# A change to a kernel

A Trainium2 kernel in raw Bass. Each change is traced through the code before it is run; then its result is given, and at the end why.

## The inputs

From the reference program:

~~~python
kernel_name = 'mk_gnn_preln_d4_gnn_r32_9aa2c1'
~~~

The reference program's inputs, by name, type and shape:

~~~text
x: float32 [3125, 256]
src: int32 [50000]
dst: int32 [50000]
edge_attr_5: float32 [50000, 5]
edge_weight: float32 [50000]
L0_gnn_edge_rep: float32 [6250, 256]
L0_gnn_W1: float32 [512, 256]
L0_gnn_g1: float32 [256]
L0_gnn_b1: float32 [256]
L0_gnn_W2a: float32 [256, 512]
L0_gnn_g2a: float32 [512]
L0_gnn_b2a: float32 [512]
L0_gnn_W2b: float32 [512, 256]
L0_gnn_g2b: float32 [256]
L0_gnn_b2b: float32 [256]
L0_gnn_epsilon: float32 []
L1_gnn_lin0_w: float32 [256, 256]
L1_gnn_lin0_b: float32 [256]
L1_gnn_conv_w: float32 [3, 256, 256]
L2_gnn_weight: float32 [256, 256]
L2_gnn_attn_l: float32 [4, 64]
L2_gnn_attn_r: float32 [4, 64]
L3_gnn_W1: float32 [256, 256]
L3_gnn_b1: float32 [256]
L3_gnn_W2: float32 [256, 256]
L3_gnn_b2: float32 [256]
L3_gnn_wa1: float32 [256]
L3_gnn_ba1: float32 [1]
L3_gnn_wa2: float32 [256]
L3_gnn_ba2: float32 [1]
~~~

## The kernel

This version passes the check below. Parts that the changes do not touch are left out, as marked.

~~~python
from contextlib import ExitStack
import concourse.bass as bass
from concourse import mybir
# ... lines 4 to 9 stand in the diff
N = 3125
E = 50000
H = 256
NT = -(-N // P)
NP = NT * P
LAST = N - (NT - 1) * P
BLK = 448
NB = -(-N // BLK)
LD = NB * BLK
JH = H // P
# ... lines 20 to 23 left out
PER = -(-E // P)
# ... lines 25 to 28 left out
SPARE = NP * LD
MROWS = NP + P
COPIES = 3
HEADS = 4
OC = H // HEADS
XW = H + 2 * HEADS
GROUPS = ((0, 4), (4, 3))
RING = 3
RINGW = 4 * BLK
ALPHA = 0.9
VECS = (("g2a", 4), ("b2a", 4), ("g2b", 2), ("b2b", 2), ("lin0_b", 2), ("ab1", 2), ("wa1", 2))
V0 = {name: sum(n for _, n in VECS[:k]) for k, (name, _) in enumerate(VECS)}
LOADS = 6 + len(VECS) + 3
WP2 = 4
WTAIL = (CH - NHALF * WP2) // (2 * HALF)
assert WTAIL * 2 * HALF + NHALF * WP2 == CH
# ... lines 45 to 50 stand in the diff
    return chain_per(j % COPIES) * i + j // COPIES
def chain_total(c):
    return chain_per(c) * ITER
class Signal:
    def __init__(self, sem):
        self.sem, self.n, self.extra = sem, 0, 0
    def on(self, ins, by=1):
        ins.then_inc(self.sem, by)
        self.n += by
        return self.n + self.extra
def wait(eng, sem, value):
    if isinstance(value, int) and value <= 0:
        return
    eng.wait_ge(sem, value)
def loop(eng, count, body, signals=()):
# ... lines 66 to 68 left out
    with eng.Fori(1, count) as i:
# ... lines 70 to 72 left out
    for s in signals:
        assert s.n == start[s] + 2 * per[s]
        s.extra = 0
        s.n = start[s] + per[s] * count
def psum_plan():
    tg = [(j, g) for j in range(JH) for g in range(-(-NT // 4))]
    pairs = [(g,) for g in range(-(-NT // 2))]
    dense = [(b0, j, b) for b0, nb in GROUPS for j in range(JH) for b in range(b0, b0 + nb)]
# ... lines 81 to 96 left out
    for li in range(3):
# ... lines 98 to 108 left out
def gnn_kernel(nc, x, src, dst, edge_weight, edge_rep, W1, g1, b1, W2a, g2a, b2a, W2b, g2b, b2b,
# ... lines 110 to 112 left out
    number = {(s, k): g for g, (s, k, _) in enumerate(plan)}
    nth, seen = [], {"A": 0, "V": 0}
    for _, _, who in plan:
        seen[who] += 1
        nth.append(seen[who])
    with ExitStack() as ctx:
        def sb(name, shape, dt=F32):
            return ctx.enter_context(nc.sbuf_tensor(name, shape, dt))
        def sem(name):
            return ctx.enter_context(nc.semaphore(name))
# ... lines 123 to 125 left out
        tab_p = nc.dram_tensor("tab_p", (NP, H), F32).ap()
        tab_q = nc.dram_tensor("tab_q", (NP, H), F32).ap()
        zbuf = nc.dram_tensor("zbuf", (P, CH, H), F32).ap()
        msum = [nc.dram_tensor(f"msum{c}", (MROWS, H), F32).ap() for c in range(COPIES)]
        tab_x = nc.dram_tensor("tab_x", (NP, XW), F32).ap()
        tab_l = nc.dram_tensor("tab_l", (NP, HEADS), F32).ap()
# ... lines 132 to 138 stand in the diff
                n *= d
            v = reg[:, at:at + n]
            if len(dims) == 1:
                return v
            if len(dims) == 2:
                return v.rearrange("p (a b) -> p a b", a=dims[0])
            return v.rearrange("p (a b c) -> p a b c", a=dims[0], b=dims[1])
        RA, RB, RC, RD, RE, RF = (k * W_ for k in range(6))
# ... lines 147 to 153 stand in the diff
        gq = view(at, 2 * HALF, H); at += 2 * HALF * H
        zz = view(at, 2 * HALF, 2 * H); at += 4 * HALF * H
        table = view(at, TC, FIELDS); at += TC * FIELDS
        midx = view(at, TC).bitcast(I32); at += TC
        g1row = view(at, H); at += H
        b1row = view(at, H); at += H
        arow = view(at, H); at += H
        brow = view(at, H); at += H
        assert at <= 6 * W_
        zin = view(RD, 2 * HALF, H)
        mo = view(RD + 2 * HALF * H, 2 * HALF, H)
        p_nat, er_nat, erT = view(RD, NT, H), view(RE, NT, H), view(RF, JH, NP)
        mean_row = view(RE + TC, H)
        tmp_i = view(RE, TC).bitcast(I32)
        zeros = ring_t[:, 0:LD]
        raw_src = ring_t[:, LD:LD + PER].bitcast(I32)
        raw_dst = ring_t[:, LD + PER:LD + 2 * PER].bitcast(I32)
        raw_w = ring_t[:, LD + 2 * PER:LD + 3 * PER]
        at = LD + 3 * PER
        eqm = [ring_t[:, at + k * P:at + (k + 1) * P] for k in range(HALF)]
        eqd = [ring_t[:, at + k * P:at + (k + 1) * P] for k in range(2)]; at += 2 * P
        eqp = [ring_t[:, at + k * P:at + (k + 1) * P] for k in range(2)]; at += 2 * P
        low = [ring_t[:, at + k * P:at + (k + 1) * P] for k in range(2)]; at += 2 * P
# ... lines 177 to 183 stand in the diff
        att = [view(RD + k * RINGW, RINGW) for k in range(2)]
        xj_tmp, oT = view(RD, NT, H), view(RC, JH, NP)
# ... lines 186 to 191 stand in the diff
        w31 = sb("w31", [P, JH, H])
        w32 = sb("w32", [P, JH, H])
        attn = w1[:, 0:2, :]
        attn_tmp = w1[:, 2:4, :]
        ab2row, wa2row = w2b[:, 0, :], w2b[:, 1, :]
# ... lines 197 to 208 left out
        high = sb("high", [P, 2, NT])
# ... lines 210 to 221 left out
        dinv = sb("dinv", [P, NT])
        a2 = sb("a2", [P, NT])
# ... lines 224 to 229 left out
        ps = [ctx.enter_context(nc.psum_tensor(f"ps{k}", [P, 512], F32)) for k in range(8)]
# ... lines 231 to 244 left out
        filled, drained_v, drained_a = sem("filled"), sem("drained_v"), sem("drained_a")
        drained = {"V": drained_v, "A": drained_a}
# ... lines 247 to 257 left out
        z_loaded = [sem(f"z_loaded{h}") for h in range(2)]
        affine, relu_done, m_rows, m_eq, m_sum, m_out, m_prep = (
            sem("affine"), sem("relu_done"), sem("m_rows"), sem("m_eq"), sem("m_sum"), sem("m_out"), sem("m_prep"))
# ... lines 261 to 269 stand in the diff
        exp_in, exp_out = sem("exp_in"), sem("exp_out")
        late_rows, xi_ready, xj_ready, out_t, out_ready, stored = (
            sem("late_rows"), sem("xi_ready"), sem("xj_ready"), sem("out_t"), sem("out_ready"), sem("stored"))
        row_free, tail0 = sem("row_free"), sem("tail0")
        def nat(d, rows=NP):
            return d[0:(NT - 1) * P].rearrange("(t p) c -> p t c", p=P)
        def bcast(v, n):
            return v.unsqueeze(2).to_broadcast([v.shape[0], v.shape[1], n])
        def empty_bank(eng, g, also=()):
            eng.wait_ge(filled, g + 1)
            return ps[g % 8]
        def tiles_of(key, per):
            return range(key[-1] * per, min(NT, key[-1] * per + per))
        dense_last = {}
        passes = ["agg0", "agg10", "agg11", "agg12", "agg3"]
        for pi, name in enumerate(passes):
            for gi, (b0, nb) in enumerate(GROUPS):
                dense_last[pi, gi] = number[name, (b0, JH - 1, b0 + nb - 1)]
        def tile_seq(pi, gi, t):
            return (pi * 2 + gi) * NT + t
        def uses_before(q):
# ... lines 291 to 302 stand in the diff
            sp.wait_ge(memset_done, 1)
            for dst_t, dram, s in ((x_nat, x, x_loaded), (er_nat, edge_rep[0:N], er_loaded)):
# ... lines 305 to 307 left out
                if s is x_loaded:
# ... lines 309 to 313 left out
            def zero_matrix(m, done):
                rows = m[0:SPARE].rearrange("(t p c) o -> p t (c o)", p=P, c=LD)
                for t in range(NT):
                    sp.dma_start(rows[:, t, :], zeros[:, :]).then_inc(done, 16)
                sp.dma_start(m[SPARE:SPARE + P], zeros[:, 0:1]).then_inc(done, 16)
            zero_matrix(counts, zeroed_c)
            for tab in (tab_p, tab_q):
                sp.dma_start(tab[N:NP], zeros[0:NP - N, 0:H]).then_inc(tables_stored, 16)
            for k, (tab, nat_t) in enumerate(((tab_p, p_nat), (tab_q, g_nat))):
# ... lines 323 to 329 left out
            sp.dma_start(w2a[:, :, :], W2a.rearrange("(j p) n -> p j n", p=P)).then_inc(w_loaded, 16)
            sp.dma_start(w2b[:, :, :], W2b.rearrange("(j p) n -> p j n", p=P)).then_inc(w_loaded, 16)
# ... lines 332 to 341 left out
            for m in msum:
                rows = m.rearrange("(p a) c -> p (a c)", p=P)
                width = MROWS * H // P // 4
                for a in range(4):
                    sp.dma_start(rows[:, a * width:(a + 1) * width], zeros[:, 0:width]).then_inc(zeroed_w, 16)
# ... lines 347 to 369 left out
            for c, r in enumerate((RB, RE, RF)):
                sp.dma_start(view(r, NT, H), msum[c][0:NP].rearrange("(t p) c -> p t c", p=P)).then_inc(en_loaded, 16)
            def stream(pi):
                rows = counts_rows if pi in (0, 4) else weights_rows
                for gi, (b0, nb) in enumerate(GROUPS):
                    for t in range(NT):
# ... lines 376 to 382 left out
                        if q >= RING:
                            wait_tile_used(sp, q - RING)
                        sp.dma_start(ring[q % RING][:, 0:nb * BLK],
                                     rows[t * P:(t + 1) * P, b0 * BLK:(b0 + nb) * BLK]).then_inc(ring_full[q % RING], 16)
            for pi in range(4):
                stream(pi)
                if pi == 0:
                    sp.wait_ge(filled, number["Q", (12,)] + 1)
                    sp.dma_start(attn[:, 0, :], attn_l.rearrange("h d -> (h d)").unsqueeze(0).to_broadcast([P, H])).then_inc(gat_loaded, 16)
                    sp.dma_start(attn[:, 1, :], attn_r.rearrange("h d -> (h d)").unsqueeze(0).to_broadcast([P, H])).then_inc(gat_loaded, 16)
            sp.wait_ge(drained_a, nth[number["xt", (NT - 1,)]])
            sp.dma_start(tab_x.rearrange("(t p) c -> p t c", p=P), xt_nat).then_inc(xt_stored, 16)
            sp.dma_start(tab_l.rearrange("(t p) c -> p t c", p=P), xt_nat[:, :, H:H + HEADS]).then_inc(xt_stored, 16)
            sp.wait_ge(filled, number["h3", (JH - 1, NB - 1)] + 1)
# ... lines 397 to 400 left out
            sp.dma_start(nat(out), x_nat[:, 0:NT - 1, :]).then_inc(stored, 16)
            sp.dma_start(out[(NT - 1) * P:(NT - 1) * P + 48], x_nat[0:48, NT - 1, :]).then_inc(stored, 16)
            sp.dma_start(out[(NT - 1) * P + 48:N], x_nat[48:LAST, NT - 1, :]).then_inc(stored, 16)
            sp.wait_ge(stored, 48)
        @block.gpsimd
        def _(pool):
# ... lines 407 to 416 left out
            pool.iota(rank[:, 2:3], [[0, 1]], base=NP, channel_multiplier=1, allow_small_or_imprecise_dtypes=True).then_inc(consts_ready, 1)
# ... lines 418 to 454 left out
            def messages(i):
                for h in range(2):
                    n = 2 * i + h
                    for c in range(COPIES):
                        last = max(j for j in range((h + 1) * HALF) if j % COPIES == c)
                        wait(pool, m_added[c], 16 * (chain_before(i, last) + 1 - chain_per(c)))
# ... lines 461 to 500 left out
        def _(act):
            act_step = Signal(ctx.enter_context(nc.semaphore("act_step")))
            def emptied(ins):
                ins.then_inc(drained_a, 1)
            def layernorm(k):
                def apply(q):
                    act.wait_ge(ln_scale, k * (NT // LG) + q + 1)
                    for t in range(q * LG, (q + 1) * LG):
                        act.activation(g_nat[:, t, :], x_nat[:, t, :], ACT.Relu, bias=sc[:, 3, t:t + 1],
                                       scale=sc[:, 2, t:t + 1]).then_inc(ln_out, 1)
                for q in range(NT // LG):
                    act.wait_ge(ln_var, k * (NT // LG) + q + 1)
                    ts = slice(q * LG, (q + 1) * LG)
                    act.activation(sc[:, 1, ts], sc[:, 0, ts], ACT.Sqrt).then_inc(ln_std, 1)
# ... lines 515 to 517 left out
            def copy_pairs(stage, dest):
                for g in range(-(-NT // 2)):
                    q = number[stage, (g,)]
                    bank = empty_bank(act, q)
                    ts = tiles_of((g,), 2)
# ... lines 523 to 526 left out
            act.wait_ge(drained_v, nth[number["hT", (JH - 1, 6)]])
# ... lines 528 to 545 left out
            def sums(i):
                for h in range(2):
                    n = 2 * i + h
                    for k in range(HALF):
# ... lines 550 to 553 left out
                        act.activation(mo[:, j, :], sum_bank[j % 2][:, 0:H], ACT.Copy).then_inc(m_out, 1)
# ... lines 555 to 561 left out
            for h in range(2):
                for k in range(HALF):
                    j = h * HALF + k
                    c = 2 * HALF * i + j
                    act.wait_ge(m_sum, c + 1)
                    act.wait_ge(m_added[j % COPIES], 16 * (chain_before(i, j) + 1 - chain_per(j % COPIES)))
# ... lines 568 to 574 stand in the diff
                for j in range(nj):
                    for b in range(NB):
                        bank = empty_bank(act, number[stage, (j, b)])
                        emptied(act.activation(dest[:, j, b * BLK:(b + 1) * BLK], bank[:, 0:BLK], ACT.Copy))
# ... lines 579 to 582 left out
                for j in range(nj):
                    act.activation(dest[:, j, 0:LD], dest[:, j, 0:LD], ACT.Relu, bias=sc[:, 3, j:j + 1],
                                   scale=sc[:, 2, j:j + 1]).then_inc(bnn_relu, 1)
# ... lines 586 to 588 left out
            act.wait_ge(filled, number["h3", (JH - 1, NB - 1)] + 1)
            for j in range(JH):
                for b in range(NB):
# ... lines 592 to 597 stand in the diff
                emptied(act.activation(xt_nat[:, t, :], bank[:, 0:XW], ACT.Copy))
            act.wait_ge(exp_in, 1)
            act.activation(al[:, :, :], al[:, :, :], ACT.Exp).then_inc(exp_out, 1)
            layernorm(3)
            for j in range(JH):
                for b in range(NB):
                    bank = empty_bank(act, number["xi", (j, b)])
                    emptied(act.activation(xiT[:, j, b * BLK:(b + 1) * BLK], bank[:, 0:BLK], ACT.Identity,
                                           bias=vec[:, V0["ab1"] + j:V0["ab1"] + j + 1]))
            for b in range(NB):
                bank = empty_bank(act, number["a1", (b,)])
                emptied(act.activation(a1row[:, b * BLK:(b + 1) * BLK], bank[:, 0:BLK], ACT.Identity,
# ... lines 610 to 625 stand in the diff
                if g >= 8:
                    who = plan[g - 8][2]
                    pe.wait_ge(drained[who], nth[g - 8])
                return ps[g % 8]
            def to_T(stage, src_nat, done, base):
                for j in range(JH):
                    for gi in range(-(-NT // 4)):
                        bank = open_bank(number[stage, (j, gi)])
                        ts = tiles_of((gi,), 4)
                        for t in ts:
                            if done is not None:
                                pe.wait_ge(done, base + t + 1)
                            m = pe.transpose(bank[:, (t - ts[0]) * P:(t - ts[0] + 1) * P],
                                             src_nat[:, t, j * P:(j + 1) * P], ident[:, :])
                        m.then_inc(filled, 1)
            def node_rows(stage, lhs, rhs, width=H, per=2, nk=JH, base=0, block_ready=None):
                for gi in range(-(-NT // per)):
                    bank = open_bank(number[stage, (gi,)])
                    ts = tiles_of((gi,), per)
                    if block_ready:
                        wait_block(block_ready, min(NB - 1, ((ts[-1] + 1) * P - 1) // BLK))
                    for t in ts:
# ... lines 648 to 651 left out
                    m.then_inc(filled, 1)
            def wait_block(name, b):
                for b0, nb in GROUPS:
                    if b0 <= b < b0 + nb:
                        pe.wait_ge(drained_v, nth[number[name, (b0, JH - 1, b)]])
            def node_cols(stage, w, rhs, nj, nk, ready=None, block_ready=None):
                for j in range(nj):
                    for b in range(NB):
                        bank = open_bank(number[stage, (j, b)])
                        if block_ready and j == 0:
                            wait_block(block_ready, b)
                        for k in range(nk):
                            if ready is not None and j == 0 and b == 0:
                                pe.wait_ge(*ready(k))
                            m = pe.matmul(bank[:, 0:BLK], w[:, k, j * P:(j + 1) * P], rhs[:, k, b * BLK:(b + 1) * BLK],
                                          start=(k == 0), stop=(k == nk - 1))
                        m.then_inc(filled, 1)
            def back(stage, src_T):
                for gi in range(-(-NT // 2)):
                    bank = open_bank(number[stage, (gi,)])
                    ts = tiles_of((gi,), 2)
                    for t in ts:
                        for j in range(JH):
# ... lines 675 to 705 stand in the diff
            pe.wait_ge(drained_v, nth[number["hT", (JH - 1, 6)]])
            node_rows("P", gT, w1)
            pe.wait_ge(er_loaded, 48)
            to_T("erT", er_nat, None, 0)
            pe.wait_ge(drained_v, nth[number["erT", (JH - 1, 6)]])
            node_rows("Q", erT, w1, base=JH)
            for k, nat_t in enumerate((p_nat, g_nat)):
                bank = open_bank(number["mean", (k,)])
                pe.wait_ge(drained_a, nth[number["P" if k == 0 else "Q", (12,)]])
                for t in range(NT):
                    m = pe.matmul(bank[:, 0:H], ones[:, :], nat_t[:, t, :], start=(t == 0), stop=(t == NT - 1))
                m.then_inc(filled, 1)
            g = number["mean", (1,)]
            pe.wait_ge(drained_v, nth[g])
            pe.wait_ge(drained_a, nth[number["Q", (12,)]])
            cnt_bank, deg_bank, stat_bank = ps[2], ps[3], ps[4]
            pe.wait_ge(memset_done, 3)
            pe.matmul(deg_bank[:, 0:NT], junk[:, :], ones[:, 0:NT], start=True, stop=False, skip_group_check=True)
            pe.matmul(stat_bank[:, :], junk[:, :], x_nat[:, 0:2, :], start=True, stop=False, skip_group_check=True)
# ... lines 725 to 781 left out
            def m_row(n, h, k):
                wait(pe, m_eq, rows_value(n - 1, k))
# ... lines 784 to 791 stand in the diff
            pe.wait_ge(bnn_relu, 3 * JH)
            pe.wait_ge(tail0, 1)
            back("back0", h3T)
            to_T("gT1", g_nat, ln_out, NT)
            pe.wait_ge(drained_v, nth[number["gT1", (JH - 1, 6)]])
            node_cols("x0", lin0, gT, JH, JH)
            pe.wait_ge(drained_a, nth[number["x0", (JH - 1, NB - 1)]])
            pe.wait_ge(sup_tail, 1)
            back("x0n", x0T)
            for gi in range(-(-NT // 4)):
                bank = open_bank(number["dinv", (gi,)])
                ts = tiles_of((gi,), 4)
                for t in ts:
                    m = pe.matmul(bank[:, (t - ts[0]) * P:(t - ts[0] + 1) * P],
# ... lines 806 to 812 stand in the diff
            to_T("gT2", g_nat, ln_out, 2 * NT)
            pe.wait_ge(drained_v, nth[number["gT2", (JH - 1, 6)]])
            pe.wait_ge(gat_w_ready, 1)
            node_rows("xt", gT, gatw, width=XW, per=1)
            to_T("gT3", g_nat, ln_out, 3 * NT)
            pe.wait_ge(drained_v, nth[number["gT3", (JH - 1, 6)]])
            node_cols("xi", w31, gT, JH, JH)
            pe.wait_ge(xi_ready, 1)
            for b in range(NB):
                bank = open_bank(number["a1", (b,)])
                for k in range(JH):
                    m = pe.matmul(bank[:, 0:BLK], vec[:, V0["wa1"] + k:V0["wa1"] + k + 1].to_broadcast([P, P]),
# ... lines 825 to 831 stand in the diff
        @block.vector
        def _(v):
            step = Signal(ctx.enter_context(nc.semaphore("dve_step")))
            loop_signals = [step]
            def do(ins):
                v.wait_ge(step.sem, step.on(ins))
            def emptied(ins):
                ins.then_inc(drained_v, 1)
            def after(g):
                v.wait_ge(drained_v, nth[g])
            def layernorm(k, ready=lambda q: None):
                def scales(q):
                    ts = slice(q * LG, (q + 1) * LG)
                    v.wait_ge(ln_std, k * (NT // LG) + q + 1)
                    do(v.reciprocal(sc[:, 2, ts], sc[:, 1, ts]))
                    v.scalar_tensor_tensor(sc[:, 3, ts], mv[:, ts, 0], -1.0, sc[:, 2, ts], ALU.mult, ALU.mult).then_inc(ln_scale, 1)
                for q in range(NT // LG):
                    ready(q)
                    ts = slice(q * LG, (q + 1) * LG)
                    for t in range(q * LG, (q + 1) * LG):
                        last = v.bn_stats(stats[:, t, :], x_nat[:, t, :])
                    do(last)
                    for t in range(q * LG, (q + 1) * LG):
                        last = v.bn_aggr(mv[:, t, :], stats[:, t, :])
                    do(last)
                    v.tensor_scalar(sc[:, 0, ts], mv[:, ts, 1], BN_EPS, None, ALU.add).then_inc(ln_var, 1)
# ... lines 858 to 860 left out
            def copy_T(stage, dest):
                for j in range(JH):
                    for gi in range(-(-NT // 4)):
                        bank = empty_bank(v, number[stage, (j, gi)])
                        ts = tiles_of((gi,), 4)
                        emptied(v.tensor_copy(dest[:, j, ts[0] * P:(ts[-1] + 1) * P], bank[:, 0:len(ts) * P]))
            def pair_bank(stage, gi):
                bank = empty_bank(v, number[stage, (gi,)])
                ts = tiles_of((gi,), 2)
                return slice(ts[0], ts[-1] + 1), bank[:, 0:len(ts) * H].rearrange("p (t c) -> p t c", c=H)
            def add_pairs(stage):
                for gi in range(-(-NT // 2)):
                    ts, got = pair_bank(stage, gi)
# ... lines 874 to 883 left out
            for k, nat_t in enumerate((p_nat, g_nat)):
                bank = empty_bank(v, number["mean", (k,)])
                v.tensor_scalar(mean_row, bank[:, 0:H], 1.0 / N, None, ALU.mult).then_inc(drained_v, 1)
                after(number["mean", (k,)])
                v.tensor_tensor(nat_t, nat_t, mean_row.unsqueeze(1).to_broadcast([P, NT, H]), ALU.subtract).then_inc(centred, 1)
                v.wait_ge(centred, k + 1)
            v.wait_ge(raw_ready, 96)
            v.wait_ge(filled, number["Q", (12,)] + 1)
# ... lines 892 to 915 left out
            def equal(n, h, k):
# ... lines 917 to 925 left out
                v.scalar_tensor_tensor(eqp[s], bank[:, 0:P], slot[:, h, k, 0:1], eqd[s], ALU.is_equal,
                                       ALU.mult).then_inc(eq_ready, 1)
# ... lines 928 to 930 left out
            def cells(n, h):
# ... lines 932 to 934 left out
                got = ps[2][:, 0:2 * HALF].rearrange("p (k f) -> p k f", f=2)
# ... lines 936 to 992 left out
            def m_half(n, h, i_of):
                wait(v, m_sum, HALF * (n - 1))
                v.tensor_copy(mslot[:, h, :], table[:, bass.ds(HALF * n, HALF), 1]).then_inc(m_prep, 1)
                hs = slice(h * HALF, (h + 1) * HALF)
                wait(v, z_loaded[h], 16 * (i_of + 1))
                do(v.tensor_tensor(zin[:, hs, :], zin[:, hs, :], arow.unsqueeze(1).to_broadcast([P, HALF, H]), ALU.mult))
# ... lines 999 to 1013 left out
            loop(v, ITER - 1, phase2, loop_signals)
            m_equal(ITER - 1, 0)
# ... lines 1016 to 1032 stand in the diff
                        v.wait_ge(drained_a, nth[number[stage, (j, b)]])
                        last = v.bn_stats(stats[:, j * NB + b, :], src_T[:, j, b * BLK:min(N, (b + 1) * BLK)])
                do(last)
                for j in range(nj):
                    last = v.bn_aggr(mv[:, j, :], stats[:, j * NB:(j + 1) * NB, :])
                do(last)
# ... lines 1039 to 1041 left out
                do(v.tensor_tensor(sc[:, 2, 0:nj], sc[:, 2, 0:nj], vec[:, V0[gam]:V0[gam] + nj], ALU.mult))
                do(v.tensor_tensor(sc[:, 3, 0:nj], mv[:, 0:nj, 0], sc[:, 2, 0:nj], ALU.mult))
                v.tensor_tensor(sc[:, 3, 0:nj], vec[:, V0[bet]:V0[bet] + nj], sc[:, 3, 0:nj], ALU.subtract).then_inc(bnn_scale, 1)
            v.memset(h3T[:, :, LD:NP], 0.0).then_inc(tail0, 1)
            add_pairs("back0")
            layernorm(1)
            copy_T("gT1", gT)
# ... lines 1049 to 1086 stand in the diff
                for j in range(JH):
                    do(v.tensor_tensor(attn_tmp[:, 0, :], gatw[:, j, 0:H], attn[:, side, :], ALU.mult))
                    do(v.tensor_reduce(gatw[:, j, H + side * HEADS:H + (side + 1) * HEADS],
# ... lines 1090 to 1096 left out
            do(v.scalar_tensor_tensor(al[:, :, :], al[:, :, :], 0.01, al[:, :, :], ALU.mult, ALU.max))
            do(v.tensor_reduce(am[:, 0, :], al[:, :, :], AX_X, ALU.max))
            v.tensor_tensor(al[:, :, :], al[:, :, :], bcast(am[:, 0, :], HEADS), ALU.subtract).then_inc(exp_in, 1)
# ... lines 1100 to 1102 left out
            do(v.tensor_tensor(al[:, :, :], al[:, :, :], bcast(am[:, 1, :], HEADS), ALU.mult))
            for hd in range(HEADS):
                last = v.tensor_tensor(mix[:, :, hd * OC:(hd + 1) * OC], xt_edge[:, :, hd * OC:(hd + 1) * OC],
                                       al[:, :, hd:hd + 1].to_broadcast([P, NT, OC]), ALU.mult)
            do(last)
            do(v.tensor_tensor(mix[:, :, 0:2 * OC], mix[:, :, 0:2 * OC], mix[:, :, 2 * OC:H], ALU.add))
            do(v.tensor_tensor(mix[:, :, 0:OC], mix[:, :, 0:OC], mix[:, :, OC:2 * OC], ALU.add))
            for hd in range(HEADS):
                last = v.tensor_tensor(x_nat[:, :, hd * OC:(hd + 1) * OC], x_nat[:, :, hd * OC:(hd + 1) * OC],
                                       mix[:, :, 0:OC], ALU.add)
            do(last)
# ... lines 1114 to 1116 left out
            do(v.tensor_tensor(x_nat, x_nat, g_nat, ALU.add))
            for j in range(JH):
                for b in range(NB):
                    v.wait_ge(drained_a, nth[number["xi", (j, b)]])
                    bs = slice(b * BLK, (b + 1) * BLK)
                    last = v.scalar_tensor_tensor(xiT[:, j, bs], xiT[:, j, bs], 0.2, xiT[:, j, bs], ALU.mult, ALU.max)
            last.then_inc(xi_ready, 1)
            v.wait_ge(gat_loaded, 64)
            for gi in range(-(-NT // 2)):
                ts, got = pair_bank("xj", gi)
# ... lines 1127 to 1133 stand in the diff
            v.tensor_scalar(a2[:, :], a2[:, :], epsc[:, 2:3], None, ALU.add).then_inc(xj_ready, 1)
            def drain_out(gi):
                b0, nb = GROUPS[gi]
                for j in range(JH):
# ... lines 1138 to 1154 stand in the diff
            v.memset(stats[:, 0, 0:1], 0.0).then_inc(out_ready, 1)
_INS = ['x', 'src', 'dst', 'edge_weight', 'L0_gnn_edge_rep', 'L0_gnn_W1', 'L0_gnn_g1', 'L0_gnn_b1', 'L0_gnn_W2a',
        'L0_gnn_g2a', 'L0_gnn_b2a', 'L0_gnn_W2b', 'L0_gnn_g2b', 'L0_gnn_b2b', 'L0_gnn_epsilon', 'L1_gnn_lin0_w',
# ... lines 1158 to 1176 left out
~~~

## The check

Each version is built for the chip and then run in the instruction-level simulator with its race detector on. The run must end, and the outputs must be finite and agree with the reference within bounds. A version can fail by a data race, a semaphore race, a deadlock, NaN or inf, wrong values, a read of memory that it has not written, or a refusal by the build. The simulator fills memory that was never written with NaN and refuses most reads of bytes that still belong to an earlier tile. The race detector takes semaphore waits and drains, with what follows from them, as order. Queue order serves between TensorE's matmuls and transposes, except in the row-tile case below; on another engine it does not order a compute instruction's write after an earlier compute instruction's read, whatever the distance. It also counts as data races, when nothing orders them, two engines on one PSUM bank and 32-partition quadrant, reads included; two matmuls from different row tiles of one tiling mode into one bank and quadrant; and two Pool instructions in which different Q7 cores both read or both write the same 16 partitions, the cores being counted from each operand's start partition. A wait on an engine's compute instruction covers its earlier compute instructions. Most reads of SBUF or PSUM bytes last written under another tensor's name are refused, padding included.

## Change 1, to the kernel above

~~~diff
--- before.py
+++ after.py
@@ -4,6 +4,7 @@
 ALU = mybir.AluOpType
 ACT = mybir.ActivationFunctionType
 F32 = mybir.dt.float32
+F32R = mybir.dt.float32r
 I32 = mybir.dt.int32
 AX_X = mybir.AxisListType.X
 P = 128
@@ -45,6 +46,7 @@
 LAG = 3
 NPAIR = -(-NT // 2)
 LG = 5
+NSPLIT = NT // LG
 def chain_per(c):
     return len([j for j in range(2 * HALF) if j % COPIES == c])
 def chain_before(i, j):
@@ -132,7 +134,10 @@
         counts_rows = counts[0:SPARE].rearrange("(r c) o -> r (c o)", c=LD)
         weights_rows = weights[0:SPARE].rearrange("(r c) o -> r (c o)", c=LD)
         W_ = NT * H
+        reg_at = -(-nc.sbuf_base // 32) * 32
         reg = sb("reg", [P, 6 * W_])
+        def rounded(name, at, n):
+            return nc.alloc_sbuf_tensor_at(name, [P, n], F32R, offset=reg_at + 4 * at)
         def view(at, *dims):
             n = 1
             for d in dims:
@@ -147,7 +152,9 @@
         x_nat = view(RA, NT, H)
         g_nat = view(RB, NT, H)
         gT = view(RC, JH, NP)
+        ring_at = -(-nc.sbuf_base // 32) * 32
         ring_t = sb("ring", [P, RING * RINGW])
+        ring_r = nc.alloc_sbuf_tensor_at("ring_r", [P, RING * RINGW], F32R, offset=ring_at)
         ring = [ring_t[:, k * RINGW:(k + 1) * RINGW] for k in range(RING)]
         at = RD
         gp = view(at, 2 * HALF, H); at += 2 * HALF * H
@@ -177,7 +184,11 @@
         junk = ring_t[:, at:at + P]; at += P
         assert at <= RING * RINGW
         uT, h2T, h3T = view(RD, JH, NP), view(RE, 2 * JH, NP), view(RD, JH, NP)
-        xs, supT, x0T, dinv_row = view(RC, NT, H), view(RD, JH, NP), view(RE, JH, NP), view(RF, LD)
+        lhs_at = ((RB, RE), (RB, RC), (RB, RC), (RB, RC), (RB, RE))
+        DR = (NB - 1) * BLK
+        rows_at = ((RF + DR, RF + DR + RINGW),) * 4 + ((RF + LD, RD + 2 * RINGW),)
+        assert DR + 2 * RINGW <= W_ and LD + RINGW <= W_ and 3 * RINGW <= W_
+        supT, x0T, dinv_row = view(RD, JH, NP), view(RE, JH, NP), view(RF, DR)
         xt_nat, xt_edge = view(RD, NT, XW), view(RD + NT * XW, NT, XW)
         mix = view(RD, NT, H)
         xiT, xj_nat, a1row = view(RD, JH, NP), view(RE, NT, H), view(RF, LD)
@@ -186,6 +197,9 @@
         w1 = sb("w1", [P, 2 * JH, H])
         w2a = sb("w2a", [P, JH, 2 * H])
         w2b = sb("w2b", [P, 2 * JH, H])
+        w2a_flat = w2a[:, :, :].rearrange("p a b -> p (a b)")
+        dinv_end = w2a_flat[:, 0:BLK]
+        out_pair = [w2a_flat[:, BLK:BLK + 2 * H].rearrange("p (t c) -> p t c", c=H), w2b[:, 2:4, :]]
         lin0 = sb("lin0", [P, JH, H])
         conv = sb("conv", [P, 3 * JH, H])
         gatw = sb("gatw", [P, JH, XW])
@@ -261,9 +275,11 @@
         m_added = [sem(f"m_added{c}") for c in range(COPIES)]
         en_loaded, en_ready = sem("en_loaded"), sem("en_ready")
         ring_full = [sem(f"ring_full{k}") for k in range(RING)]
-        ring_used, att_sig, att_ready, att_used = sem("ring_used"), sem("att_sig"), sem("att_ready"), sem("att_used")
+        ring_used, att_sig, att_mul = sem("ring_used"), sem("att_sig"), sem("att_mul")
+        rows_high, rows_low = sem("rows_high"), sem("rows_low")
+        lhs_in, lhs_high, lhs_low = sem("lhs_in"), sem("lhs_high"), sem("lhs_low")
         bnn_var, bnn_std, bnn_scale, bnn_relu = sem("bnn_var"), sem("bnn_std"), sem("bnn_scale"), sem("bnn_relu")
-        xs_ready, sup_tail = sem("xs_ready"), sem("sup_tail")
+        sup_tail = sem("sup_tail")
         gat_w_ready, xt_stored, gi_ready, gat_loaded, edge_l, edge_x = (
             sem("gat_w_ready"), sem("xt_stored"), sem("gi_ready"), sem("gat_loaded"), sem("edge_l"), sem("edge_x"))
         gi_cleared = sem("gi_cleared")
@@ -291,12 +307,54 @@
             return q + 1 - (q + 1) // NT
         FIRST3 = tile_seq(4, 0, 0)
         def wait_tile_used(eng, q):
-            if q >= FIRST3:
-                eng.wait_ge(att_ready, q - FIRST3 + 1)
-            elif q % NT == NT - 1:
+            if q % NT == NT - 1:
                 eng.wait_ge(filled, dense_last[q // NT // 2, q // NT % 2] + 1)
             else:
                 eng.wait_ge(ring_used, uses_before(q))
+        lhs_r = {at: rounded(f"lhs_r{at // W_}", at, W_) for at in sorted({at for pair in lhs_at for at in pair})}
+        rows_r = {at: rounded(f"rows_r{k}", at, RINGW) for k, at in enumerate(sorted({at for pair in rows_at for at in pair}))}
+        def lhs_part(pi, part):
+            return view(lhs_at[pi][part], NT, H)
+        def lhs_split(pi, part):
+            return lhs_r[lhs_at[pi][part]][:, :].rearrange("p (t c) -> p t c", c=H)
+        def rows_part(pi, q):
+            return view(rows_at[pi][q % 2], RINGW)
+        def rows_split(pi, q):
+            return rows_r[rows_at[pi][q % 2]][:, :]
+        def low_part(q):
+            return ring_r[:, q % RING * RINGW:(q % RING + 1) * RINGW]
+        def lhs_step(pi, s):
+            return {0: 0, 2: NSPLIT, 3: NSPLIT + NPAIR, 4: NSPLIT + 2 * NPAIR}[pi] + s + 1
+        def high_rows(pi, gi, t):
+            q = tile_seq(pi, gi, t)
+            w = GROUPS[gi][1] * BLK
+            if pi == 4:
+                nc.scalar.wait_ge(att_mul, q - FIRST3 + 1)
+            else:
+                nc.scalar.wait_ge(ring_full[q % RING], 16 * (q // RING + 1))
+            if q >= 2:
+                wait_tile_used(nc.scalar, q - 2)
+            out_v = rows_split(pi, q)[:, 0:w]
+            if pi in (0, 4):
+                nc.scalar.activation(out_v, ring[q % RING][:, 0:w], ACT.Copy).then_inc(rows_high, 1)
+            else:
+                nc.scalar.activation(out_v, ring[q % RING][:, 0:w], ACT.Identity,
+                                     scale=dinv[:, t:t + 1]).then_inc(rows_high, 1)
+        def low_rows(pi, gi, t):
+            q = tile_seq(pi, gi, t)
+            w = GROUPS[gi][1] * BLK
+            tile = ring[q % RING][:, 0:w]
+            nc.vector.wait_ge(rows_high, q + 1)
+            if pi in (0, 4):
+                nc.vector.tensor_tensor(low_part(q)[:, 0:w], tile, rows_part(pi, q)[:, 0:w], ALU.subtract).then_inc(rows_low, 1)
+            else:
+                nc.vector.scalar_tensor_tensor(low_part(q)[:, 0:w], tile, dinv[:, t:t + 1], rows_part(pi, q)[:, 0:w],
+                                               ALU.mult, ALU.subtract).then_inc(rows_low, 1)
+        def low_group(pi, gi, skip, drain=None):
+            for t in range(skip, NT):
+                if t == 2 and drain:
+                    drain()
+                low_rows(pi, gi, t)
         block = ctx.enter_context(nc.Block())
         @block.sync
         def _(sp):
@@ -568,7 +626,19 @@
                     act.activation(mo[:, j, :], sum_bank[j % 2][:, 0:H], ACT.Copy).then_inc(m_out, 1)
                 if h == 0:
                     relu_half(NHALF - 1, 1)
-            act.wait_ge(en_ready, 1)
+            def high_lhs(pi, s, dest, got):
+                act.wait_ge(lhs_in, lhs_step(pi, s))
+                act.activation(dest, got, ACT.Copy).then_inc(lhs_high, 1)
+            def high_steps(pi):
+                for s in range(NSPLIT):
+                    ts = slice(s * LG, (s + 1) * LG)
+                    high_lhs(pi, s, lhs_split(pi, 0)[:, ts, :], lhs_part(pi, 1)[:, ts, :])
+            def high_pass(pi, skip):
+                for gi in range(len(GROUPS)):
+                    for t in range(skip if gi == 0 else 0, NT):
+                        high_rows(pi, gi, t)
+            high_steps(0)
+            high_pass(0, 0)
             for stage, dest, nj in (("h2", h2T, 2 * JH), ("h3", h3T, JH)):
                 if stage == "h3":
                     act.wait_ge(filled, number["h2", (2 * JH - 1, NB - 1)] + 1)
@@ -592,6 +662,16 @@
                     bank = empty_bank(act, number["x0", (j, b)])
                     emptied(act.activation(x0T[:, j, b * BLK:(b + 1) * BLK], bank[:, 0:BLK], ACT.Relu,
                                            bias=vec[:, V0["lin0_b"] + j:V0["lin0_b"] + j + 1]))
+            for t in range(2):
+                high_rows(1, 0, t)
+            for li in range(3):
+                for gi in range(NPAIR) if li else ():
+                    ts = slice(2 * gi, min(NT, 2 * gi + 2))
+                    high_lhs(1 + li, gi, lhs_split(1, 0)[:, ts, :], out_pair[gi % 2][:, 0:ts.stop - ts.start, :])
+                high_pass(1 + li, 2)
+                if li < 2:
+                    for t in range(2):
+                        high_rows(2 + li, 0, t)
             layernorm(2)
             for t in range(NT):
                 bank = empty_bank(act, number["xt", (t,)])
@@ -610,16 +690,18 @@
                                        bias=epsc[:, 1:2]))
             act.wait_ge(xj_ready, 1)
             act.wait_ge(drained_a, nth[number["a1", (NB - 1,)]])
-            u = 0
-            for b0, nb in GROUPS:
-                for t in range(NT):
-                    if u >= 2 and (u - 2) % NT == NT - 1:
-                        act.wait_ge(filled, dense_last[4, (u - 2) // NT] + 1)
-                    elif u >= 2:
-                        act.wait_ge(att_used, uses_before(u - 2))
-                    act.activation(att[u % 2][:, 0:nb * BLK], a1row[:, b0 * BLK:(b0 + nb) * BLK], ACT.Sigmoid,
-                                   bias=a2[:, t:t + 1]).then_inc(att_sig, 1)
-                    u += 1
+            high_steps(4)
+            def sigmoid(u):
+                if u >= 2:
+                    act.wait_ge(att_mul, u - 1)
+                t, (b0, nb) = u % NT, GROUPS[u // NT]
+                act.activation(att[u % 2][:, 0:nb * BLK], a1row[:, b0 * BLK:(b0 + nb) * BLK], ACT.Sigmoid,
+                               bias=a2[:, t:t + 1]).then_inc(att_sig, 1)
+            sigmoid(0)
+            for u in range(len(GROUPS) * NT):
+                if u + 1 < len(GROUPS) * NT:
+                    sigmoid(u + 1)
+                high_rows(4, u // NT, u % NT)
         @block.tensor
         def _(pe):
             def open_bank(g):
@@ -675,31 +757,32 @@
                             o = (t - ts[0]) * H + j * P
                             m = pe.transpose(bank[:, o:o + P], src_T[:, j, t * P:(t + 1) * P], ident[:, :])
                     m.then_inc(filled, 1)
-            def dense(pi, lhs, ready=None):
+            def dense(pi):
                 name = passes[pi]
                 for gi, (b0, nb) in enumerate(GROUPS):
                     for t in range(NT):
                         q = tile_seq(pi, gi, t)
-                        u = q - FIRST3
-                        if ready is not None and gi == 0:
-                            pe.wait_ge(*ready(t))
-                        if pi == 4:
-                            pe.wait_ge(att_ready, u + 1)
-                            rows = att[u % 2]
-                        else:
-                            pe.wait_ge(ring_full[q % RING], 16 * (q // RING + 1))
-                            rows = ring[q % RING]
+                        if gi == 0:
+                            if pi == 1:
+                                pe.wait_ge(drained_v, nth[number["x0n", (t // 2,)]])
+                            else:
+                                pe.wait_ge(lhs_low, lhs_step(pi, t // LG if pi in (0, 4) else t // 2))
+                        pe.wait_ge(rows_low, q + 1)
+                        high, low = rows_split(pi, q), low_part(q)
                         for j in range(JH):
-                            for b in range(b0, b0 + nb):
-                                g = number[name, (b0, j, b)]
-                                bank = open_bank(g) if t == 0 else ps[g % 8]
-                                m = pe.matmul(bank[:, 0:BLK], lhs[:, t, j * P:(j + 1) * P],
-                                              rows[:, (b - b0) * BLK:(b - b0 + 1) * BLK],
-                                              start=(t == 0), stop=(t == NT - 1))
-                                if t == NT - 1:
-                                    m.then_inc(filled, 1)
+                            lhs = [lhs_split(pi, part)[:, t, j * P:(j + 1) * P] for part in range(2)]
+                            for part, rows in ((0, high), (0, low), (1, high)):
+                                for b in range(b0, b0 + nb):
+                                    g = number[name, (b0, j, b)]
+                                    first = t == 0 and part == 0 and rows is high
+                                    last = t == NT - 1 and part == 1
+                                    bank = open_bank(g) if first else ps[g % 8]
+                                    m = pe.matmul(bank[:, 0:BLK], lhs[part], rows[:, (b - b0) * BLK:(b - b0 + 1) * BLK],
+                                                  start=first, stop=last)
+                                    if last:
+                                        m.then_inc(filled, 1)
                         if t < NT - 1:
-                            m.then_inc(att_used if pi == 4 else ring_used, 1)
+                            m.then_inc(ring_used, 1)
             pe.wait_ge(consts_ready, 8)
             to_T("hT", g_nat, ln_out, 0)
             pe.wait_ge(w1_loaded, 16)
@@ -784,8 +867,7 @@
                 pe.matmul(row_slot(k)[:, 0:P], mslot[:, h, k:k + 1].to_broadcast([P, P]), ident[:, :],
                           start=True, stop=True).then_inc(m_rows, 1)
             loop(pe, ITER, phase2)
-            pe.wait_ge(en_ready, 1)
-            dense(0, g_nat)
+            dense(0)
             pe.wait_ge(w_loaded, 16 * LOADS)
             node_cols("h2", w2a, uT, 2 * JH, JH, block_ready="agg0")
             node_cols("h3", w2b, h2T, JH, 2 * JH, ready=lambda k: (bnn_relu, k + 1))
@@ -806,7 +888,7 @@
                                   dinv[:, t:t + 1].to_broadcast([P, P]), ident[:, :], start=True, stop=True)
                 m.then_inc(filled, 1)
             for li in range(3):
-                dense(1 + li, xs, lambda t: (xs_ready, li * NPAIR + t // 2 + 1))
+                dense(1 + li)
                 if li == 0:
                     pe.wait_ge(conv_loaded, 16)
                 node_rows(f"cv{li}", supT, conv, base=li * JH, block_ready=f"agg1{li}")
@@ -825,7 +907,7 @@
                                   xiT[:, k, b * BLK:(b + 1) * BLK], start=(k == 0), stop=(k == JH - 1))
                 m.then_inc(filled, 1)
             node_rows("xj", gT, w32)
-            dense(4, xj_nat)
+            dense(4)
             pe.wait_ge(drained_v, nth[dense_last[4, 1]])
             pe.wait_ge(out_t, 1)
             back("back3", oT)
@@ -1016,17 +1098,37 @@
             m_half(NHALF - 1, 1, ITER - 1)
             m_equal(ITER - 1, 1)
             v.wait_ge(en_loaded, 48)
-            do(v.tensor_tensor(g_nat, g_nat, view(RE, NT, H), ALU.add))
-            v.tensor_tensor(g_nat, g_nat, view(RF, NT, H), ALU.add).then_inc(en_ready, 1)
+            def low_lhs(pi, s, ts, got):
+                v.wait_ge(lhs_high, lhs_step(pi, s))
+                v.tensor_tensor(lhs_split(pi, 1)[:, ts, :], got, lhs_part(pi, 0)[:, ts, :],
+                                ALU.subtract).then_inc(lhs_low, 1)
+            def low_step(pi, s):
+                ts = slice(s * LG, (s + 1) * LG)
+                low_lhs(pi, s, ts, lhs_part(pi, 1)[:, ts, :])
+            def low_pair(pi, gi):
+                ts = slice(2 * gi, min(NT, 2 * gi + 2))
+                low_lhs(pi, gi, ts, out_pair[gi % 2][:, 0:ts.stop - ts.start, :])
+            for s in range(NSPLIT + 1):
+                if s < NSPLIT:
+                    ts = slice(s * LG, (s + 1) * LG)
+                    en = lhs_part(0, 1)[:, ts, :]
+                    do(v.tensor_tensor(en, en, g_nat[:, ts, :], ALU.add))
+                    v.tensor_tensor(en, en, view(RF, NT, H)[:, ts, :], ALU.add).then_inc(lhs_in, 1)
+                if s:
+                    low_step(0, s - 1)
             v.wait_ge(w_loaded, 16 * LOADS)
             do(v.tensor_scalar(epsc[:, 3:4], epsc[:, 0:1], 1.0, None, ALU.add))
-            for b0, nb in GROUPS:
+            def drain_agg0(gi):
+                b0, nb = GROUPS[gi]
                 for j in range(JH):
                     for b in range(b0, b0 + nb):
                         bank = empty_bank(v, number["agg0", (b0, j, b)])
                         bs = slice(b * BLK, (b + 1) * BLK)
                         emptied(v.scalar_tensor_tensor(uT[:, j, bs], gT[:, j, bs], epsc[:, 3:4], bank[:, 0:BLK],
                                                        ALU.mult, ALU.add))
+            low_group(0, 0, 0)
+            low_group(0, 1, 0, lambda: drain_agg0(0))
+            drain_agg0(1)
             for r, (stage, src_T, nj, gam, bet) in enumerate((("h2", h2T, 2 * JH, "g2a", "b2a"), ("h3", h3T, JH, "g2b", "b2b"))):
                 for j in range(nj):
                     for b in range(NB):
@@ -1049,38 +1151,62 @@
             v.wait_ge(filled, number["h3", (JH - 1, NB - 1)] + 1)
             v.memset(x0T[:, :, LD:NP], 0.0)
             v.memset(supT[:, :, LD:NP], 0.0).then_inc(sup_tail, 1)
-            for gi in range(-(-NT // 2)):
+            v.wait_ge(filled, number["x0", (JH - 1, NB - 1)] + 1)
+            for gi in range(NPAIR):
                 ts, got = pair_bank("x0n", gi)
-                emptied(v.tensor_copy(g_nat[:, ts, :], got))
+                do(v.tensor_copy(lhs_split(1, 0)[:, ts, :], got))
+                emptied(v.tensor_tensor(lhs_split(1, 1)[:, ts, :], got, lhs_part(1, 0)[:, ts, :],
+                                        ALU.subtract))
             for gi in range(-(-NT // 4)):
                 bank = empty_bank(v, number["dinv", (gi,)])
                 o = gi * 4 * P
-                n = min(4 * P, LD - o)
-                emptied(v.tensor_scalar(dinv_row[:, o:o + n], bank[:, 0:n], 1.0 - ALPHA, None, ALU.mult))
+                end = min(o + 4 * P, LD)
+                pieces = [(row, lo, max(o, lo), min(end, hi)) for row, lo, hi in ((dinv_row, 0, DR), (dinv_end, DR, LD))
+                          if max(o, lo) < min(end, hi)]
+                for row, lo, a, z in pieces:
+                    ins = v.tensor_scalar(row[:, a - lo:z - lo], bank[:, a - o:z - o], 1.0 - ALPHA, None, ALU.mult)
+                    if z < end:
+                        do(ins)
+                emptied(ins)
             after(number["dinv", (6,)])
-            def scale_pair(gi):
-                ts = slice(2 * gi, min(NT, 2 * gi + 2))
-                v.tensor_tensor(xs[:, ts, :], g_nat[:, ts, :], bcast(dinv[:, ts], H), ALU.mult).then_inc(xs_ready, 1)
-            v.wait_ge(filled, number["x0", (JH - 1, NB - 1)] + 1)
-            for gi in range(NPAIR):
-                scale_pair(gi)
+            def drain_agg1(li, gi):
+                b0, nb = GROUPS[gi]
+                for j in range(JH):
+                    for b in range(b0, b0 + nb):
+                        bank = empty_bank(v, number[f"agg1{li}", (b0, j, b)])
+                        bs = slice(b * BLK, (b + 1) * BLK)
+                        scale_row = dinv_row[:, bs] if b < NB - 1 else dinv_end
+                        do(v.tensor_tensor(supT[:, j, bs], bank[:, 0:BLK], scale_row, ALU.mult))
+                        emptied(v.scalar_tensor_tensor(supT[:, j, bs], x0T[:, j, bs], ALPHA, supT[:, j, bs],
+                                                       ALU.mult, ALU.add))
+            for t in range(2):
+                low_rows(1, 0, t)
             for li in range(3):
-                for b0, nb in GROUPS:
-                    for j in range(JH):
-                        for b in range(b0, b0 + nb):
-                            bank = empty_bank(v, number[f"agg1{li}", (b0, j, b)])
-                            bs = slice(b * BLK, (b + 1) * BLK)
-                            do(v.tensor_tensor(supT[:, j, bs], bank[:, 0:BLK], dinv_row[:, bs], ALU.mult))
-                            emptied(v.scalar_tensor_tensor(supT[:, j, bs], x0T[:, j, bs], ALPHA, supT[:, j, bs],
-                                                           ALU.mult, ALU.add))
-                for gi in range(-(-NT // 2)):
+                low_group(1 + li, 0, 2)
+                low_group(1 + li, 1, 0, lambda: drain_agg1(li, 0))
+                drain_agg1(li, 1)
+                if li < 2:
+                    for t in range(2):
+                        low_rows(2 + li, 0, t)
+                for gi in range(NPAIR):
                     ts, got = pair_bank(f"cv{li}", gi)
-                    emptied(v.scalar_tensor_tensor(g_nat[:, ts, :], got, 0.0, g_nat[:, ts, :], ALU.max, ALU.add))
+                    n = ts.stop - ts.start
                     if li < 2:
+                        pair = out_pair[gi % 2][:, 0:n, :]
+                        if gi >= 2:
+                            v.wait_ge(lhs_low, lhs_step(2 + li, gi - 2))
+                        emptied(v.scalar_tensor_tensor(pair, got, 0.0, lhs_part(1, 0)[:, ts, :], ALU.max, ALU.add))
                         after(number[f"cv{li}", (gi,)])
-                        scale_pair(gi)
-                after(number[f"cv{li}", (12,)])
-            do(v.tensor_tensor(x_nat, x_nat, g_nat, ALU.add))
+                        v.tensor_tensor(pair, pair, lhs_part(1, 1)[:, ts, :], ALU.add).then_inc(lhs_in, 1)
+                        if gi:
+                            low_pair(2 + li, gi - 1)
+                    else:
+                        emptied(v.scalar_tensor_tensor(g_nat[:, ts, :], got, 0.0, g_nat[:, ts, :], ALU.max, ALU.add))
+                        after(number[f"cv{li}", (gi,)])
+                        do(v.tensor_tensor(g_nat[:, ts, :], g_nat[:, ts, :], lhs_part(1, 1)[:, ts, :], ALU.add))
+                        do(v.tensor_tensor(x_nat[:, ts, :], x_nat[:, ts, :], g_nat[:, ts, :], ALU.add))
+                if li < 2:
+                    low_pair(2 + li, NPAIR - 1)
             layernorm(2)
             v.wait_ge(gat_loaded, 32)
             for side in range(2):
@@ -1127,7 +1253,11 @@
                 n = ts.stop - ts.start
                 emptied(v.tensor_tensor(xj_nat[:, ts, :], got, ab2row.unsqueeze(1).to_broadcast([P, n, H]), ALU.add))
             after(number["xj", (12,)])
-            do(v.scalar_tensor_tensor(xj_nat, xj_nat, 0.2, xj_nat, ALU.mult, ALU.max))
+            for s in range(NSPLIT):
+                ts = slice(s * LG, (s + 1) * LG)
+                v.scalar_tensor_tensor(xj_nat[:, ts, :], xj_nat[:, ts, :], 0.2, xj_nat[:, ts, :], ALU.mult,
+                                       ALU.max).then_inc(lhs_in, 1)
+            v.wait_ge(lhs_in, lhs_step(4, NSPLIT - 1))
             v.wait_ge(filled, number["a1", (NB - 1,)] + 1)
             do(v.tensor_tensor(xj_tmp, xj_nat, wa2row.unsqueeze(1).to_broadcast([P, NT, H]), ALU.mult))
             do(v.tensor_reduce(a2[:, :], xj_tmp, AX_X, ALU.add))
@@ -1138,17 +1268,21 @@
                     for b in range(b0, b0 + nb):
                         bank = empty_bank(v, number["agg3", (b0, j, b)])
                         emptied(v.tensor_copy(oT[:, j, b * BLK:(b + 1) * BLK], bank[:, 0:BLK]))
-            u = 0
-            for gi, (b0, nb) in enumerate(GROUPS):
-                for t in range(NT):
-                    q = tile_seq(4, gi, t)
-                    v.wait_ge(att_sig, u + 1)
-                    v.wait_ge(ring_full[q % RING], 16 * (q // RING + 1))
-                    v.tensor_tensor(att[u % 2][:, 0:nb * BLK], att[u % 2][:, 0:nb * BLK], ring[q % RING][:, 0:nb * BLK],
-                                    ALU.mult).then_inc(att_ready, 1)
-                    u += 1
-                    if t == 1 and gi == 1:
-                        drain_out(0)
+            for s in range(NSPLIT):
+                low_step(4, s)
+            def count_att(u):
+                q, w = FIRST3 + u, GROUPS[u // NT][1] * BLK
+                v.wait_ge(att_sig, u + 1)
+                v.wait_ge(ring_full[q % RING], 16 * (q // RING + 1))
+                v.tensor_tensor(ring[q % RING][:, 0:w], att[u % 2][:, 0:w], ring[q % RING][:, 0:w],
+                                ALU.mult).then_inc(att_mul, 1)
+            count_att(0)
+            for u in range(len(GROUPS) * NT):
+                if u + 1 < len(GROUPS) * NT:
+                    count_att(u + 1)
+                low_rows(4, u // NT, u % NT)
+                if u == NT + 1:
+                    drain_out(0)
             drain_out(1)
             v.memset(oT[:, :, LD:NP], 0.0).then_inc(out_t, 1)
             add_pairs("back3")
~~~

### Trace

1. Hunks in order.
- `F32R`, `NSPLIT = NT // LG` = 5 (NT = 25, NPAIR = 13, `W_` = 6400, RINGW = 1792, LD = 3136).
- `reg_at`, `rounded`: new F32R tensors placed over `reg`.
- `ring_r`: an F32R tensor over `ring_t`.
- `lhs_at`, `rows_at`, DR = 2688; `xs` goes; `dinv_row` shrinks to DR.
- `dinv_end`, `out_pair`: views into `w2a` and `w2b`.
- Semaphores: `att_mul`, `rows_high`, `rows_low`, `lhs_in`, `lhs_high`, `lhs_low` added; `att_ready`, `att_used`, `xs_ready` gone.
- `wait_tile_used` loses its FIRST3 branch; helpers `lhs_part`/`lhs_split`, `rows_part`/`rows_split`, `low_part`, `high_rows`, `low_rows`.
- ScalarE: `high_steps`, `high_pass`, `sigmoid`; `en_ready` wait removed.
- TensorE: `dense` issues three F32R matmuls per block.
- VectorE: split of the node operand, `drain_agg0`, `drain_agg1`, `count_att`.

2. Names over the same bytes. `lhs_r` keys are RB, RC, RE, giving tensors `lhs_r1`, `lhs_r2`, `lhs_r4`. `rows_r` holds four tensors at RD+3584, RF+2688, RF+3136, RF+4480. Each comes from `nc.alloc_sbuf_tensor_at(name, [P, n], F32R, offset=reg_at + 4 * at)`, so it carries its own name. `lhs_part` and `rows_part` return `view(...)`, slices of `reg`. The asserts hold: 2688+3584 = 6272, 3136+1792 = 4928, 5376, all at most 6400. `sbuf_base` and `alloc_sbuf_tensor_at` are builder internals whose code is not printed. If the offsets are right, the aliases cover the bytes of `reg` and `ring`.

3. Operand legality. ScalarE and VectorE write F32R into SBUF, a 4-byte type at element-aligned addresses. Matmuls take F32R for both operands and write 448 fp32 columns, within one bank. The PSUM page of the Trainium skill mentions float32r matmuls as run on trn2. Whether the builder accepts F32R outputs from these engines: the Trainium skill does not say. No DMA targets an F32R tensor; `stream` still writes `ring`.

4. Pass 0, node operand, first trip s = 0. `lhs_at[0]` = (RB, RE).
- VectorE: `en = lhs_part(0, 1)[:, 0:5, :]` is `reg` at RE, filled by the DMA `view(r, NT, H)` under `en_loaded` = 48. It adds `g_nat` and RF, then `lhs_in` = 1.
- ScalarE `high_lhs(0, 0, ...)`: waits `lhs_in` ≥ `lhs_step(0, 0)` = 1, then `act.activation(dest, got, ACT.Copy)` with `dest = lhs_split(0, 0)[:, 0:5, :]`, that is `lhs_r1` over RB. `got` is `reg` at RE, last written under `reg`: fine. The overwrite of `g_nat` tiles 0..4 follows their read, since `do` ended it before `lhs_in`. `lhs_high` = 1.
- VectorE s = 1 adds tiles 5..9 (still `reg` everywhere), then `low_step(0, 0)`.

5. Under which name does `low_lhs` read the high part? It waits `lhs_high` ≥ 1, then issues `v.tensor_tensor(lhs_split(pi, 1)[:, ts, :], got, lhs_part(pi, 0)[:, ts, :], ALU.subtract)`. The second input is `view(RB, NT, H)[:, 0:5, :]`, a slice of `reg`. Those bytes were last written in step 4 under `lhs_r1`. The check states that most reads of bytes last written under another tensor's name are refused. The ordering is sound, so no race precedes it; the read itself meets the name rule. This happens on every schedule, in the first `low_step`.

6. The same pattern recurs. `high_rows` writes `rows_split(pi, q)` (`rows_r1` at RF+2688 for q = 0), and `low_rows` reads `rows_part(pi, q)`, a `reg` view of it. In x0n, `tensor_copy(lhs_split(1, 0))` is followed by a read of `lhs_part(1, 0)`. The cv2 branch reads `g_nat` over RB, last written as `lhs_r1`. The matmul reads are consistent: `lhs_r`, `rows_r` and `ring_r` are read under the names that wrote them. Ring slots are rewritten by DMA under `ring` before ScalarE reads `tile`.

7. Can something fail before step 5? ScalarE's first new instruction waits on `lhs_in`, which follows `en_loaded`. TensorE lost `pe.wait_ge(en_ready, 1)`; `dense(0)` now waits `lhs_low` ≥ 1 and `rows_low` ≥ 1, both after step 5. Nothing new executes on PE earlier.

8. Rows buffer against the RF sum. `high_rows(0, 0, 0)` writes RF+2688..4480, which held `msum[2]` tiles 10..17. ScalarE reaches it after `high_steps(0)`, whose last wait is `lhs_in` ≥ 5, attached to the last RF read. That wait closes it.

9. Semaphore counts. `lhs_step`: pass 0 gives 1..5, pass 2 gives 6..18, pass 3 gives 19..31, pass 4 gives 32..36. `lhs_in` increments 5, 13, 13, 5; `lhs_high` and `lhs_low` match. Pass 1 uses `drained_v` of x0n. `ring_used` now counts all passes: q = 200 needs `uses_before(200)` = 201 − 8 = 193, and 8 groups × 24 + 1 = 193. `rows_high` and `rows_low` run in q order on both engines: pass 1 starts at q = 50 after 50 tiles of pass 0.

10. Deadlock at the group boundary. Group 0 uses 8 banks. q = 25 (`gi` = 1, t = 0): PE needs `rows_low` ≥ 26 and drained banks. VectorE issues low rows q = 25, 26, then drains at t == 2. `high_rows` q = 26 waits tile 24 through `filled`, available. q = 27 waits `ring_used` for tile 25, which PE gives after the drain, and the drain precedes `low_rows` q = 27. No cycle. In pass 4, `count_att(u+1)` needs `ring_full` of q+1, which waits on tile q−2, and `drain_out(0)` comes at u = 26 after `low_rows` for u = 25, 26; `count_att(27)` needs tile u = 24 finished, which does not depend on the drain. That closes too. Some lines of `stream` are left out.

11. Later region conflicts. `uT` at RD does not touch RF+2688 onward or RE during pass 0. The h2 copies into RE/RF by ScalarE follow `filled` of h2 groups, issued after all `dense(0)` matmuls. `dinv_end` overwrites `w2a` after `filled` of h3. `high_rows(1, 0, 0)` waits tile 48 and follows x0. In pass 4 `a1row` (RF 0..3136) lies below RF+3136, and `att` (RD 0..3584) below RD+3584. The precision of the hi/lo split drops only the low×low term.

12. Weighing. Ordering and counts are closed by printed waits, and no deadlock appears. The first definite fault in the printed lines is step 5: `low_lhs` reads `reg` at RB after ScalarE wrote it as `lhs_r1`, certain on every schedule if the name rule covers tensors placed by `alloc_sbuf_tensor_at`. A refusal of F32R operands or of the overlapping allocation at build would come earlier but is not shown by any printed line. The forecast is a refused read of bytes held under another name.

Verdict before the run: it reads memory that it has not written, or goes out of bounds (chance of passing: 30 in 100).

### Result

The version read memory that it had not written, or went out of bounds.

~~~text
RuntimeError: Attempt to read data for sbuf tensor reg (id: 6) accessed memory that's potentially conflicting with
  - lhs_r1_50 (line 140, 
~~~

## Trying a fix

Step 5 found it: the message names a read of `reg` refused against `lhs_r1_50`, the tensor over RB; it is cut after "line 140,". The read must carry the name that wrote the bytes, as must the places in step 6. Mending `lhs_part` and `rows_part` serves nearly all of them.

~~~diff
--- before.py
+++ after.py
@@ -315,9 +315,11 @@
         rows_r = {at: rounded(f"rows_r{k}", at, RINGW) for k, at in enumerate(sorted({at for pair in rows_at for at in pair}))}
         def lhs_part(pi, part):
-            return view(lhs_at[pi][part], NT, H)
+            if part == 1 and pi in (0, 4):
+                return view(lhs_at[pi][part], NT, H)
+            return lhs_r[lhs_at[pi][part]][:, :].bitcast(F32).rearrange("p (t c) -> p t c", c=H)
         def lhs_split(pi, part):
             return lhs_r[lhs_at[pi][part]][:, :].rearrange("p (t c) -> p t c", c=H)
         def rows_part(pi, q):
-            return view(rows_at[pi][q % 2], RINGW)
+            return rows_r[rows_at[pi][q % 2]][:, :].bitcast(F32)
         def rows_split(pi, q):
             return rows_r[rows_at[pi][q % 2]][:, :]
@@ -1202,5 +1204,5 @@
                             low_pair(2 + li, gi - 1)
                     else:
-                        emptied(v.scalar_tensor_tensor(g_nat[:, ts, :], got, 0.0, g_nat[:, ts, :], ALU.max, ALU.add))
+                        emptied(v.scalar_tensor_tensor(g_nat[:, ts, :], got, 0.0, lhs_part(1, 0)[:, ts, :], ALU.max, ALU.add))
                         after(number[f"cv{li}", (gi,)])
                         do(v.tensor_tensor(g_nat[:, ts, :], g_nat[:, ts, :], lhs_part(1, 1)[:, ts, :], ALU.add))
~~~

Each rounded part is now read under its writer's name. RE in passes 0 and 4 is still read through `reg`, which wrote it before the split. The cv2 branch reads RB through `lhs_r1` and writes `g_nat` under `reg`. Addresses, counts and waits stay. The risks are the bitcast from F32R to F32, a conflicting read in left-out lines, or an ordering or accuracy fault that the refusal hid. A pass is more likely than not. Chance of passing: 76 in 100.

The patched version passed the check.

The pass confirms that the refusal came from the names and that the build takes the bitcasts. It hands the engines the same addresses and waits as before, so it only quiets the check; the patched version was not run on a chip. Nothing of the change is given up. The runs tested the three edits together, so none is proven alone. The printed lines show no other place to mend.

## Why change 1 failed

The rule that decides the case is that most reads of bytes last written under another tensor's name are refused. It comes from the check. Before the change every access to RB went through a slice of `reg`, so writer and reader shared one name. By the code, the `lhs_high` wait orders the read after the write, so only the checker objects.

The trace in hindsight. Step 5 decided it, with the writer, reader and rule that the runs bear out. Step 6 left out the `li < 2` reads of `lhs_part(1, 0)` and `lhs_part(1, 1)` and the cv2 read of `lhs_part(1, 1)`, which the patched version also takes under the writer's name. The runs settle the doubts of steps 2 and 3: the build accepts the F32R outputs and the overlapping allocation, `lhs_r1` does overlap `reg`, and the name rule covers `alloc_sbuf_tensor_at` tensors. Step 10 rested partly on left-out lines of `stream`. The patched version changes no wait of steps 8 to 11, and it ran without a race or a deadlock in the simulator.

To carry over. When a change lays a second named tensor over an existing buffer, list for every read of those bytes the name of the last writer. A correct semaphore wait does not satisfy this check; reading through the writer's tensor does, with `.bitcast` where the dtype must differ.
